# A change to a kernel

A Trainium2 kernel in raw Bass. Each change is traced through the code before it is run; then its result is given, and at the end why.

## The inputs

From the reference program:

~~~python
kernel_name = 'mk_adj_resnorm_d1_adj_r2_20b569'
_drawn_inputs = setup_inputs
def setup_inputs(seed: int=0):
    np.random.seed(seed)
    _w = jnp.asarray
    def _rec_inputs():
        import jax
        import jax.numpy as jnp
        _gk = jax.random.key(seed)
        x = 0.0002141 + 1 * jax.random.normal(jax.random.fold_in(_gk, 1), (8192, 128), jnp.float32)
        _a = jax.random.bernoulli(jax.random.fold_in(_gk, 2), 0.000976562, (8192, 8192))
        _a = jnp.logical_or(_a, jnp.swapaxes(_a, -1, -2))
        _a = jnp.logical_or(_a, jnp.eye(8192, dtype=bool))
        adj = _a.astype(jnp.int32)
        return (x, adj)
    x, adj = _rec_inputs()
    def _L0_gnn_setup():
        import jax, jax.numpy as jnp
        import numpy as np
        N, IN_DIM, OUT_DIM, K = (3072, 128, 32, 4)
        NEG_SLOPE = 0.2
        key = jax.random.key(seed)
        k1, k2, k3, k4 = jax.random.split(key, 4)
        h = jax.random.normal(k1, (N, IN_DIM), dtype=jnp.float32)
        adj = jax.random.randint(k2, (N, N), 0, 2, dtype=jnp.int32)
        W = jax.random.normal(k3, (OUT_DIM * K, IN_DIM), dtype=jnp.float32) * (1.414 / np.sqrt(IN_DIM))
        a = jax.random.normal(k4, (K, 2 * OUT_DIM), dtype=jnp.float32) * (1.414 / np.sqrt(OUT_DIM))
        return {'h': h, 'adj': adj, 'W': W, 'a': a}
    _L0_gnn_all = _L0_gnn_setup()
    _L0_gnn_in = {k: v for k, v in _L0_gnn_all.items() if k in ('W', 'a')}
    del _L0_gnn_all
    return {'x': x, 'adj': adj, 'L0_gnn_W': _L0_gnn_in['W'], 'L0_gnn_a': _L0_gnn_in['a']}
def setup_inputs(seed=0):
    import zlib
    import numpy as np
    out = dict(_drawn_inputs(seed))
    spreads = {}
    factors = {}
    for name, (base, spread) in spreads.items():
        noise = np.random.default_rng([zlib.crc32(name.encode()), seed]).standard_normal(out[name].shape)
        drawn = base * np.exp(spread * noise) if base else spread * noise
        out[name] = jnp.asarray(drawn.astype(out[name].dtype))
    for name, factor in factors.items():
        out[name] = (out[name] * factor).astype(out[name].dtype)
    return out
~~~

## The kernel

This version passes the check below.

~~~python
from contextlib import ExitStack
import concourse.bass as bass
from concourse import mybir
def gat_layernorm(nc, x, adj, W, a, out):
    fp32, bf16, fp16, i32 = mybir.dt.float32, mybir.dt.bfloat16, mybir.dt.float16, mybir.dt.int32
    ALU = mybir.AluOpType
    ACT = mybir.ActivationFunctionType
    AX = mybir.AxisListType
    P = 128
    N, D_IN = x.shape
    HEADS, D_OUT = a.shape[0], a.shape[1] // 2
    D_ALL = HEADS * D_OUT
    SLOPE, EPS = 0.2, 1e-5
    STEEP = 2.0 ** 40
    EXPONENT_BITS = 0x7F800000
    TINY = 1e-37
    IB = 4
    ROWS = IB * P
    GROUPS = N // ROWS
    JB = N // P
    TJ = 4
    OCT = 8
    OCTS = JB // OCT
    XT = N // ROWS
    NB = 4
    NM = 2 * NB
    HC = D_OUT + 1
    BP, FP = 3, 2
    BC, FC = BP * HC, FP * HC
    CH = BC + FC
    CHUNKS = IB * HEADS
    PER_BANK = 512 // CH
    BANKS = -(-CHUNKS // PER_BANK)
    DVE_BANKS = BANKS // 2
    ACT_BANKS = BANKS - DVE_BANKS
    USED = PER_BANK * CH
    ACT_HEADS = 3
    LIGHT = (2, 6)
    PC = D_ALL + 2 * HEADS
    ctx = ExitStack()
    with ctx:
        def sb(name, shape, dt):
            return ctx.enter_context(nc.sbuf_tensor(name, shape, dt))
        def sem(name):
            return ctx.enter_context(nc.semaphore(name))
        G_words = sb("G", [P, JB, HEADS * BC], bf16)
        G = G_words[:, :, :].rearrange("p j (h s c) -> p j h s c", h=HEADS, s=BP)
        F = sb("F", [P, JB, HEADS, FP, HC], fp16)
        M = sb("M", [P, JB, HEADS, FP, HC], fp16)
        s_all = sb("s_all", [P, 2, HEADS, ROWS], fp32)
        adj_t = sb("adj_t", [P, 2, IB, OCT * P], bf16)
        mask = sb("mask", [P, NM, ROWS], bf16)
        step = sb("step", [P, NB, ACT_HEADS, ROWS], bf16)
        T = sb("T", [P, NB, HEADS, ROWS], bf16)
        xr = sb("xr", [P, 2, IB, D_IN], fp32)
        res, y = xr[:, 0], xr[:, 1]
        T_words = T[:, :, :, :].rearrange("p n h r -> p (n h r)").bitcast(fp32)
        w_sb, identf, proj = T_words[:, 0:D_IN], T_words[:, D_IN:D_IN + P], T_words[:, D_IN + P:D_IN + P + PC]
        a_blk = sb("a_blk", [P, 2 * HEADS], fp32)
        identb = sb("identb", [P, P], bf16)
        zeros = sb("zeros", [P, 2], bf16)
        d_act = sb("d_act", [P, OCT, ACT_HEADS], fp32)
        d_dve = sb("d_dve", [P, OCT, 2], fp32)
        s_row = T_words[0:HEADS, 512:512 + 2 * ROWS].rearrange("p (n r) -> p n r", n=2)
        sd = sb("sd", [P, JB, 2 * HEADS], fp32)
        d_steep, d_neg = sd[:, :, 0:HEADS], sd[:, :, HEADS:2 * HEADS]
        Bv, Fv = (s_all[:, 1, h, 0:JB * HEADS].rearrange("p (j h) -> p j h", h=HEADS) for h in range(2))
        alpha = sb("alpha", [P, JB, HEADS], fp32)
        beta = sb("beta", [P, JB, HEADS], fp32)
        d_part = sb("d_part", [P, HEADS], fp32)
        d_max = sb("d_max", [P, HEADS], fp32)
        wh_part = sb("wh_part", [P, 2 * XT], fp32)
        wh_big = sb("wh_big", [P, 2], fp32)
        sigma = sb("sigma", [P, 2], fp32)
        late = sb("late", [P, CHUNKS * CH], fp32)
        wide = late[:, 0:2 * TJ * HEADS * 2 * HC].rearrange("p (n t h k c) -> p n t h k c", n=2, t=TJ, h=HEADS, k=2)
        xT = late[:, 0:2 * ROWS].rearrange("p (n r) -> p n r", n=2)
        acc_sb = late[:, :].rearrange("p (k c) -> p k c", c=CH)
        rden = sb("rden", [P, IB, HEADS], fp32)
        stats = sb("stats", [P, IB, 6], fp32)
        mv = sb("mv", [P, IB, 2], fp32)
        rstd = sb("rstd", [P, IB], fp32)
        eps_t = sb("eps_t", [P, 1], fp32)
        half_t = sb("half_t", [P, IB], fp32)
        Wh = G_words[:, :, :].bitcast(fp32)[:, :, 0:D_ALL]
        bank = [ctx.enter_context(nc.psum_tensor(f"bank{n}", [P, 512], fp32)) for n in range(8)]
        acc, tr, sp = bank[0:BANKS], bank[BANKS:8], bank[BANKS - 2:BANKS]
        trb = [t[:, :].bitcast(bf16) for t in tr]
        sT = nc.dram_tensor("sT_scratch", [HEADS, N], fp32, kind="Internal").ap()
        x_v = x.rearrange("(t b p) f -> t p b f", b=IB, p=P)
        o_v = out.rearrange("(t b p) f -> t p b f", b=IB, p=P)
        adj_v = adj.rearrange("(g b p) (c n) -> g c p b n", b=IB, p=P, n=OCT * P)
        sT_v = sT.rearrange("h (t n) -> t h n", n=ROWS)
        consts_set = sem("consts_set")
        w_loaded = sem("w_loaded")
        x_loaded = [sem(f"x_loaded{n}") for n in range(2)]
        xT_psum = sem("xT_psum")
        xT_copied = sem("xT_copied")
        wT_psum = sem("wT_psum")
        proj_set = sem("proj_set")
        wh_psum = sem("wh_psum")
        wh_copied = sem("wh_copied")
        s_copied = sem("s_copied")
        s_stored = sem("s_stored")
        s_loaded = [sem(f"s_loaded{n}") for n in range(2)]
        d_part_set = sem("d_part_set")
        d_max_set = sem("d_max_set")
        args_set = sem("args_set")
        exps_set = sem("exps_set")
        wide_set = sem("wide_set")
        part_set = sem("part_set")
        f_set = sem("f_set")
        m_set = sem("m_set")
        rest1_set = sem("rest1_set")
        rest2_set = sem("rest2_set")
        adj_loaded = [sem(f"adj_loaded{n}") for n in range(2)]
        transposed = sem("transposed")
        mask_set = sem("mask_set")
        step_pool_set = sem("step_pool_set")
        step_set = sem("step_set")
        d_act_set = sem("d_act_set")
        d_dve_set = sem("d_dve_set")
        T_dve = sem("T_dve")
        T_act = sem("T_act")
        T_pool = sem("T_pool")
        early_done = sem("early_done")
        block_done = sem("block_done")
        acc_done = sem("acc_done")
        acc_dve = sem("acc_dve")
        acc_act = sem("acc_act")
        res_loaded = sem("res_loaded")
        top_set = sem("top_set")
        sums_set = sem("sums_set")
        var_set = sem("var_set")
        rstd_set = sem("rstd_set")
        y_set = sem("y_set")
        stored = sem("stored")
        dve_chain = sem("dve_chain")
        def chunks_of(b):
            return min(PER_BANK, CHUNKS - b * PER_BANK)
        def counts(eng, q, n):
            return [q + k + 1 if isinstance(q, int) else eng.snap(q + k + 1) for k in range(n)]
        block = ctx.enter_context(nc.Block())
        LEAD = NB
        def done(n):
            return n + LEAD
        @block.sync
        def _(sync):
            sync.sem_inc(stored, 16 * LEAD)
            sync.sem_inc(s_stored, 16 * LEAD)
            sync.dma_start(w_sb, W[:, :]).then_inc(w_loaded, 16)
            sync.wait_ge(consts_set, 1)
            for h in range(HEADS):
                for side in range(2):
                    sync.dma_start(a_blk[h * D_OUT:(h + 1) * D_OUT, side * HEADS + h:side * HEADS + h + 1],
                                   a[h:h + 1, side * D_OUT:(side + 1) * D_OUT].rearrange("o n -> n o")
                                   ).then_inc(w_loaded, 16)
            def x_tile(t, n, waits):
                if waits:
                    sync.wait_ge(xT_psum, t - 1)
                sync.dma_start(xr[:, n], x_v[t]).then_inc(x_loaded[n], 16)
            def s_store(t, n):
                sync.wait_ge(s_copied, done(t + 1))
                sync.dma_start(sT_v[t], s_row[:, n]).then_inc(s_stored, 16)
            x_tile(0, 0, False)
            x_tile(1, 1, False)
            with sync.Fori(0, XT // 2 - 1) as u:
                t = 2 * u
                for n in range(2):
                    x_tile(t + n + 2, n, True)
                    s_store(t + n, n)
            for n in range(2):
                s_store(XT - 2 + n, n)
            sync.wait_ge(s_stored, 16 * done(XT))
            def load_s(g, n):
                src = sT_v[g].unsqueeze(0).to_broadcast([P, HEADS, ROWS])
                sync.dma_start(s_all[:, n], src).then_inc(s_loaded[n], 16)
            load_s(0, 0)
            def group(g, n, first=False, last=False):
                if not first:
                    sync.wait_ge(y_set, done(g))
                    sync.dma_start(o_v[g - 1], y).then_inc(stored, 16)
                else:
                    sync.wait_ge(part_set, done(3 * (JB // TJ)))
                if not last:
                    load_s(g + 1, 1 - n)
                sync.dma_start(res, x_v[g]).then_inc(res_loaded, 16)
            group(0, 0, first=True)
            with sync.Fori(0, GROUPS // 2 - 1) as u:
                g = 2 * u + 1
                group(g, 1)
                group(g + 1, 0)
            group(GROUPS - 1, 1, last=True)
            sync.wait_ge(y_set, done(GROUPS))
            sync.dma_start(o_v[GROUPS - 1], y).then_inc(stored, 16)
            sync.wait_ge(stored, 16 * done(GROUPS))
        @block.gpsimd
        def _(pool):
            pool.sem_inc(T_pool, LEAD)
            for n in range(2):
                nc.gpsimd.dma_start(adj_t[:, n], adj_v[0, n]).then_inc(adj_loaded[n], 16)
            nc.gpsimd.memset(a_blk[:, :], 0.0)
            nc.gpsimd.memset(zeros[:, :], 0.0)
            nc.gpsimd.memset(eps_t[:, :], EPS)
            nc.gpsimd.memset(half_t[:, :], -0.5)
            nc.gpsimd.memset(identb[:, :], 0.0)
            nc.gpsimd.memset(identf, 0.0).then_inc(consts_set, 1)
            pool.wait_ge(consts_set, 1)
            nc.gpsimd.affine_select(out=identb[:, :], in_=identb[:, :], compare_op=ALU.not_equal, fill=1.0,
                                    base=0, pattern=[[-1, P]], channel_multiplier=1).then_inc(consts_set, 1)
            nc.gpsimd.affine_select(out=identf, in_=identf, compare_op=ALU.not_equal, fill=1.0,
                                    base=0, pattern=[[-1, P]], channel_multiplier=1).then_inc(consts_set, 1)
            pool.wait_ge(d_part_set, 1)
            nc.gpsimd.partition_all_reduce(d_max[:, :], d_part[:, :], P, bass.bass_isa.ReduceOp.max).then_inc(d_max_set, 1)
            pool.wait_ge(d_part_set, 2)
            nc.gpsimd.partition_all_reduce(wh_big[:, 1:2], wh_big[:, 0:1], P, bass.bass_isa.ReduceOp.max).then_inc(d_max_set, 1)
            with pool.Fori(0, JB // TJ // 2) as u:
                m = 2 * u
                for n in range(2):
                    pool.wait_ge(part_set, done(3 * m + n + 3))
                    nc.gpsimd.tensor_tensor(wide[:, n, :, :, 0], wide[:, n, :, :, 0], G[:, bass.ds((m + n) * TJ, TJ), :, 1, :],
                                            ALU.subtract).then_inc(rest2_set, 1)
            def load_tile(g, c, t, n):
                pool.wait_ge(transposed, (t - 1) * OCT)
                nc.gpsimd.dma_start(adj_t[:, n], adj_v[g, c]).then_inc(adj_loaded[n], 16)
            def inverse_deviation(g):
                pool.wait_ge(var_set, g + 1)
                nc.gpsimd.tensor_tensor(rstd[:, :], mv[:, :, 1], half_t[:, :], ALU.pow).then_inc(rstd_set, 1)
            def add_parts(g):
                top, low = acc_sb[:, :, 0:HC], acc_sb[:, :, BC:BC + HC]
                pool.wait_ge(acc_act, done((g + 1) * ACT_BANKS))
                pool.wait_ge(acc_dve, done((g + 1) * DVE_BANKS))
                nc.gpsimd.tensor_tensor(top, top, acc_sb[:, :, HC:2 * HC], ALU.add).then_inc(top_set, 1)
                nc.gpsimd.tensor_tensor(low, low, acc_sb[:, :, BC + HC:CH], ALU.add)
                pool.wait_ge(top_set, g + 1)
                nc.gpsimd.tensor_tensor(top, top, acc_sb[:, :, 2 * HC:BC], ALU.add).then_inc(sums_set, 1)
            def octet(g, o, half, load=True, next_group=False, sums_of=None, rstd_of=None):
                if load:
                    g_next, o_next = (g + 1, 0) if next_group else (g, o + 1)
                    load_tile(g_next, o_next, g * OCTS + o + 1, 1 - half)
                nth = counts(pool, g * JB + o * OCT, OCT)
                for k in range(OCT):
                    pool.wait_ge(mask_set, nth[k])
                    pool.wait_ge(block_done if k in LIGHT else early_done, nth[k])
                    pool.wait_ge(step_pool_set, nth[k])
                    for h in range(2 if k in LIGHT else 1):
                        last = nc.gpsimd.tensor_tensor(T[:, k % NB, h], step[:, k % NB, h], mask[:, k % NM], ALU.mult)
                    last.then_inc(T_pool, 1)
                    if k == 3 and sums_of is not None:
                        add_parts(sums_of)
                    if k == 3 and rstd_of is not None:
                        inverse_deviation(rstd_of)
            def group(g, first=False, last=False):
                octet(g, 0, 0, load=not first, sums_of=None if first else g - 1)
                octet(g, 1, 1, rstd_of=None if first else g - 1)
                with pool.Fori(1, OCTS // 2 - 1) as u:
                    for half in range(2):
                        octet(g, 2 * u + half, half)
                octet(g, OCTS - 2, 0)
                octet(g, OCTS - 1, 1, load=not last, next_group=True)
            group(0, first=True)
            with pool.Fori(1, GROUPS - 1) as g:
                group(g)
            group(GROUPS - 1, last=True)
            add_parts(GROUPS - 1)
            inverse_deviation(GROUPS - 1)
        @block.scalar
        def _(act):
            for ready in (step_set, part_set, xT_copied, s_copied, acc_act):
                act.sem_inc(ready, LEAD)
            act.wait_ge(wT_psum, 1)
            nc.scalar.copy(proj, sp[0][:, 0:PC]).then_inc(proj_set, 1)
            with act.Fori(0, XT // 2) as u:
                t = 2 * u
                for n in range(2):
                    act.wait_ge(xT_psum, t + n + 1)
                    if n == 0:
                        act.wait_ge(wh_psum, done(t))
                    nc.scalar.copy(xT[:, n], tr[n][:, :]).then_inc(xT_copied, 1)
                for n in range(2):
                    act.wait_ge(wh_psum, done(t + n + 1))
                    act.wait_ge(s_stored, 16 * done(t))
                    nc.scalar.copy(s_row[:, n], sp[n][0:HEADS, :]).then_inc(s_copied, 1)
            act.wait_ge(args_set, 1)
            nc.scalar.activation(Bv[:, :, :], Bv[:, :, :], ACT.Exp)
            nc.scalar.activation(Fv[:, :, :], Fv[:, :, :], ACT.Exp, scale=SLOPE)
            nc.scalar.activation(alpha[:, :, :], alpha[:, :, :], ACT.Exp)
            nc.scalar.activation(beta[:, :, :], beta[:, :, :], ACT.Exp).then_inc(exps_set, 1)
            with act.Fori(0, JB // TJ // 2) as u:
                m = 2 * u
                for part, ready in ((0, wide_set), (1, rest1_set), (2, rest2_set)):
                    for n in range(2):
                        act.wait_ge(ready, m + n + 1)
                        blk = bass.ds((m + n) * TJ, TJ)
                        last = nc.scalar.copy(G[:, blk, :, part, :], wide[:, n, :, :, 0])
                        if part == 0:
                            last = nc.scalar.activation(F[:, blk, :, 0, :], wide[:, n, :, :, 1], ACT.Copy,
                                                        scale=sigma[:, 0:1])
                        last.then_inc(part_set, 1)
            def octet(g, o, n, after_first=None):
                nth = counts(act, g * JB + o * OCT, OCT)
                act.wait_ge(step_set, nth[0] + (LEAD - 1))
                nc.scalar.copy(d_act[:, :, :], d_steep[:, bass.ds(o * OCT, OCT), 0:ACT_HEADS]).then_inc(d_act_set, 1)
                act.wait_ge(d_act_set, g * OCTS + o + 1)
                for k in range(OCT):
                    act.wait_ge(T_act, nth[k])
                    act.wait_ge(T_pool, nth[k])
                    heads = ACT_HEADS - (k in LIGHT)
                    for h in range(heads):
                        last = nc.scalar.activation(step[:, k % NB, h], s_all[:, n, h], ACT.Sigmoid, scale=STEEP,
                                                    bias=d_act[:, k, h:h + 1])
                        if h == (k in LIGHT):
                            last.then_inc(step_pool_set, 1)
                        elif h == (0 if k in LIGHT else heads - 1):
                            last.then_inc(step_set, 1)
                    if k == 0 and after_first is not None:
                        take_sums(after_first)
            def take_sums(g):
                act.wait_ge(acc_done, g + 1)
                act.wait_ge(y_set, done(g))
                for b in range(DVE_BANKS, BANKS):
                    n_ch = chunks_of(b)
                    nc.scalar.copy(late[:, b * USED:b * USED + n_ch * CH], acc[b][:, 0:n_ch * CH]).then_inc(acc_act, 1)
            def group(g, n, first=False):
                act.wait_ge(s_loaded[n], 8 * (g + 2 - n))
                octet(g, 0, n, None if first else g - 1)
                with act.Fori(1, OCTS) as o:
                    octet(g, o, n)
            group(0, 0, first=True)
            with act.Fori(0, GROUPS // 2 - 1) as u:
                g = 2 * u + 1
                group(g, 1)
                group(g + 1, 0)
            group(GROUPS - 1, 1)
            take_sums(GROUPS - 1)
        @block.vector
        def _(dve):
            links = [0]
            def link(ins):
                links[0] += 1
                ins.then_inc(dve_chain, 1)
                return links[0]
            for ready in (T_act, T_dve, wh_copied, acc_dve, y_set):
                dve.sem_inc(ready, LEAD)
            with dve.Fori(0, XT // 2) as u:
                t = 2 * u
                for n in range(2):
                    dve.wait_ge(wh_psum, done(t + n + 1))
                    for half in range(2):
                        src = acc[2 * n + half][:, 0:2 * PC].rearrange("p (b c) -> p b c", b=2)
                        blk = bass.ds((t + n) * IB + 2 * half, 2)
                        nc.vector.tensor_copy(Wh[:, blk, :], src[:, :, 0:D_ALL])
                        nc.vector.tensor_reduce(wh_part[:, bass.ds(2 * (t + n) + half, 1)], src[:, :, 0:D_ALL], AX.XY,
                                                ALU.max, apply_absolute_value=True)
                        nc.vector.tensor_copy(sd[:, blk, :], src[:, :, D_ALL:PC]).then_inc(wh_copied, 1)
            dve.wait_ge(wh_copied, done(2 * XT))
            s_c, d_c = sd[:, :, 0:HEADS], sd[:, :, HEADS:2 * HEADS]
            nc.vector.tensor_reduce(d_part[:, :], d_c.rearrange("p j h -> p h j"), AX.X, ALU.max).then_inc(d_part_set, 1)
            dve.wait_ge(dve_chain, link(nc.vector.tensor_reduce(wh_big[:, 0:1], wh_part[:, :], AX.X, ALU.max)))
            nc.vector.tensor_scalar(wh_big[:, 0:1], wh_big[:, 0:1], 1.0, None, ALU.max).then_inc(d_part_set, 1)
            dve.wait_ge(d_max_set, 1)
            D_b = d_max[:, :].unsqueeze(1).to_broadcast([P, JB, HEADS])
            nc.vector.tensor_tensor(Bv[:, :, :], d_c, D_b, ALU.subtract)
            nc.vector.tensor_tensor(Fv[:, :, :], d_c, D_b, ALU.subtract)
            dve.wait_ge(dve_chain, link(nc.vector.tensor_tensor(alpha[:, :, :], s_c, D_b, ALU.add)))
            dve.wait_ge(dve_chain, link(nc.vector.scalar_tensor_tensor(
                beta[:, :, :], alpha[:, :, :], SLOPE, alpha[:, :, :], ALU.mult, ALU.max)))
            zs = late[:, 0:JB * HEADS].rearrange("p (j h) -> p j h", h=HEADS)
            dve.wait_ge(dve_chain, link(nc.vector.tensor_tensor(zs, alpha[:, :, :], beta[:, :, :], ALU.subtract)))
            dve.wait_ge(dve_chain, link(nc.vector.scalar_tensor_tensor(
                beta[:, :, :], alpha[:, :, :], SLOPE, beta[:, :, :], ALU.mult, ALU.subtract)))
            dve.wait_ge(dve_chain, link(nc.vector.tensor_scalar(d_steep, d_neg, STEEP, None, ALU.mult)))
            nc.vector.tensor_scalar(d_neg, d_neg, -1.0, None, ALU.mult)
            nc.vector.tensor_copy(alpha[:, :, :], zs).then_inc(args_set, 1)
            dve.wait_ge(d_max_set, 2)
            dve.wait_ge(dve_chain, link(nc.vector.tensor_scalar(
                sigma[:, 0:1].bitcast(i32), wh_big[:, 1:2].bitcast(i32), EXPONENT_BITS, None, ALU.bitwise_and)))
            dve.wait_ge(dve_chain, link(nc.vector.tensor_scalar(sigma[:, 1:2], sigma[:, 0:1], 2.0 ** -14, None, ALU.mult)))
            dve.wait_ge(dve_chain, link(nc.vector.reciprocal(sigma[:, 0:1], sigma[:, 1:2])))
            dve.wait_ge(exps_set, 1)
            nc.vector.tensor_scalar(beta[:, :, :], beta[:, :, :], sigma[:, 1:2], -1.0, ALU.mult, ALU.mult)
            def weigh(m, n):
                blk = bass.ds((m + n) * TJ, TJ)
                wh = Wh[:, blk, :].rearrange("p j (h c) -> p j h c", h=HEADS)
                for k, v in enumerate((Bv, Fv)):
                    vb = v[:, blk, :]
                    nc.vector.tensor_copy(wide[:, n, :, :, k, D_OUT], vb)
                    last = nc.vector.tensor_tensor(wide[:, n, :, :, k, 0:D_OUT], wh,
                                                   vb.unsqueeze(3).to_broadcast([P, TJ, HEADS, D_OUT]), ALU.mult)
                last.then_inc(wide_set, 1)
            dve.wait_ge(args_set, 1)
            with dve.Fori(0, JB // TJ // 2) as u:
                m = 2 * u
                dve.wait_ge(part_set, done(3 * m))
                for n in range(2):
                    weigh(m, n)
                for n in range(2):
                    dve.wait_ge(part_set, done(3 * m + n + 1))
                    blk = bass.ds((m + n) * TJ, TJ)
                    for t in range(TJ):
                        last = nc.vector.scalar_tensor_tensor(
                            F[:, (m + n) * TJ + t, :, 1, :], wide[:, n, t, :, 1], sigma[:, 0:1],
                            F[:, (m + n) * TJ + t, :, 0, :], ALU.mult, ALU.subtract)
                    last.then_inc(f_set, 1)
                    nc.vector.tensor_tensor(wide[:, n, :, :, 0], wide[:, n, :, :, 0], G[:, blk, :, 0, :],
                                            ALU.subtract).then_inc(rest1_set, 1)
            dve.wait_ge(f_set, JB // TJ)
            nc.vector.tensor_scalar(M[:, :, :, :, :], F[:, :, :, :, :], -1.0, None, ALU.mult).then_inc(m_set, 1)
            def take_mask(k, nth):
                dve.wait_ge(transposed, nth)
                nc.vector.tensor_scalar(mask[:, k % NM], trb[k % 2][:, 0:ROWS], 0.0, None,
                                        ALU.not_equal).then_inc(mask_set, 1)
            def octet(g, o, n, ahead=True):
                nth = counts(dve, g * JB + o * OCT, OCT + 1)
                dve.wait_ge(T_dve, nth[0] + (LEAD - 1))
                nc.vector.tensor_copy(d_dve[:, :, :], d_neg[:, bass.ds(o * OCT, OCT), 2:HEADS]).then_inc(d_dve_set, 1)
                dve.wait_ge(d_dve_set, g * OCTS + o + 1)
                for k in range(OCT):
                    b = k % NB
                    dve.wait_ge(mask_set, nth[k])
                    dve.wait_ge(early_done, nth[k])
                    def whole(h):
                        return nc.vector.scalar_tensor_tensor(T[:, b, h], s_all[:, n, h], d_dve[:, k, h - 2:h - 1],
                                                              mask[:, k % NM], ALU.is_ge, ALU.mult)
                    whole(3).then_inc(T_dve, 1)
                    if k + 1 < OCT or ahead:
                        take_mask(k + 1, nth[k + 1])
                    dve.wait_ge(block_done, nth[k])
                    if k in LIGHT:
                        whole(2).then_inc(T_act, 1)
                    else:
                        dve.wait_ge(step_set, nth[k] + LEAD)
                        nc.vector.tensor_tensor(T[:, b, 1:ACT_HEADS], step[:, b, 1:ACT_HEADS],
                                                mask[:, k % NM].unsqueeze(1).to_broadcast([P, ACT_HEADS - 1, ROWS]),
                                                ALU.mult).then_inc(T_act, 1)
                    yield
            def finish(g):
                got = [0]
                def wait_last(ins):
                    got[0] += 1
                    ins.then_inc(dve_chain, 1)
                    dve.wait_ge(dve_chain, CHAIN0 + g * CHAIN_STEP + got[0])
                rows = bass.ds(g * IB, IB)
                def per_row(v, width):
                    return v.rearrange("p b h -> p (b h)").unsqueeze(2).to_broadcast([P, CHUNKS, width])
                top, low = acc_sb[:, :, 0:HC], acc_sb[:, :, BC:BC + HC]
                for _ in range(3):
                    yield
                dve.wait_ge(sums_set, g + 1)
                nc.vector.tensor_tensor(low, low, per_row(beta[:, rows, :], HC), ALU.mult)
                wait_last(nc.vector.tensor_tensor(top, top, per_row(alpha[:, rows, :], HC), ALU.mult))
                yield
                wait_last(nc.vector.tensor_tensor(top, top, low, ALU.add))
                yield
                wait_last(nc.vector.tensor_scalar(rden[:, :, :], top[:, :, D_OUT].rearrange("p (b h) -> p b h", h=HEADS),
                                                  TINY, None, ALU.max))
                wait_last(nc.vector.reciprocal(rden[:, :, :], rden[:, :, :]))
                dve.wait_ge(stored, 16 * done(g))
                wait_last(nc.vector.tensor_tensor(y.rearrange("p b (h c) -> p (b h) c", h=HEADS), top[:, :, 0:D_OUT],
                                                  per_row(rden[:, :, :], D_OUT), ALU.mult))
                yield
                dve.wait_ge(res_loaded, 16 * g + 16)
                wait_last(nc.vector.tensor_tensor(y, y, res, ALU.add))
                yield
                for b in range(IB):
                    last = nc.vector.bn_stats(stats[:, b], y[:, b])
                wait_last(last)
                yield
                for b in range(IB):
                    last = nc.vector.bn_aggr(mv[:, b], stats[:, b])
                wait_last(last)
                nc.vector.tensor_scalar(mv[:, :, 1], mv[:, :, 1], EPS, None, ALU.add).then_inc(var_set, 1)
                yield
                yield
                dve.wait_ge(rstd_set, g + 1)
                for b in range(IB):
                    last = nc.vector.tensor_scalar(y[:, b], y[:, b], mv[:, b, 0:1], rstd[:, b:b + 1],
                                                   ALU.subtract, ALU.mult)
                last.then_inc(y_set, 1)
            CHAIN0, CHAIN_STEP = links[0], 8
            def take_sums(g):
                dve.wait_ge(acc_done, g + 1)
                for b in range(DVE_BANKS):
                    nc.vector.tensor_copy(late[:, b * USED:(b + 1) * USED], acc[b][:, 0:USED]).then_inc(acc_dve, 1)
            def group(g, n, first=False, last=False):
                dve.wait_ge(s_loaded[n], 8 * (g + 2 - n))
                steps = octet(g, 0, n)
                next(steps)
                if first:
                    for _ in steps:
                        pass
                else:
                    take_sums(g - 1)
                    closing = finish(g - 1)
                    for steps in (steps, octet(g, 1, n)):
                        for _ in steps:
                            next(closing, None)
                    for _ in closing:
                        pass
                with dve.Fori(1 if first else 2, OCTS - last) as o:
                    for _ in octet(g, o, n):
                        pass
                if last:
                    for _ in octet(g, OCTS - 1, n, ahead=False):
                        pass
            take_mask(0, 1)
            group(0, 0, first=True)
            with dve.Fori(0, GROUPS // 2 - 1) as u:
                g = 2 * u + 1
                group(g, 1)
                group(g + 1, 0)
            group(GROUPS - 1, 1, last=True)
            take_sums(GROUPS - 1)
            for _ in finish(GROUPS - 1):
                pass
        @block.tensor
        def _(pe):
            for ready in (early_done, block_done, wh_psum):
                pe.sem_inc(ready, LEAD)
            pe.wait_ge(consts_set, 3)
            pe.wait_ge(w_loaded, 16 * (1 + 2 * HEADS))
            nc.tensor.transpose(sp[0][:, 0:P], w_sb, identf)
            nc.tensor.matmul(sp[0][:, P:PC], w_sb, a_blk[:, :], start=True, stop=True).then_inc(wT_psum, 1)
            pe.wait_ge(proj_set, 1)
            with pe.Fori(0, XT // 2) as u:
                t = 2 * u
                for n in range(2):
                    pe.wait_ge(x_loaded[n], 8 * t + 16)
                    pe.wait_ge(xT_copied, done(t))
                    for b in range(IB):
                        last = nc.tensor.transpose(tr[n][:, b * P:(b + 1) * P], xr[:, n, b], identf)
                    last.then_inc(xT_psum, 1)
                for n in range(2):
                    pe.wait_ge(xT_copied, done(t + n + 1))
                    if n == 0:
                        pe.wait_ge(wh_copied, done(2 * t))
                        pe.wait_ge(s_copied, done(t))
                    for b in range(IB):
                        nc.tensor.matmul(acc[2 * n + b // 2][:, (b % 2) * PC:(b % 2 + 1) * PC],
                                         xT[:, n, b * P:(b + 1) * P], proj, start=True, stop=True)
                    nc.tensor.matmul(sp[n][0:HEADS, :], proj[:, D_ALL:D_ALL + HEADS], xT[:, n],
                                     start=True, stop=True).then_inc(wh_psum, 1)
            def transpose_block(pair, half, k, nth=None):
                b = k % 2
                pair, half = (pair + 1, 0) if half and k >= OCT else (pair, half + k // OCT)
                if k % OCT == 0:
                    pe.wait_ge(adj_loaded[half], 16 * pair + 16)
                if nth is not None:
                    pe.wait_ge(mask_set, nth[k - 2])
                for r in range(IB):
                    last = nc.tensor.transpose(trb[b][:, r * P:(r + 1) * P],
                                               adj_t[:, half, r, k % OCT * P:(k % OCT + 1) * P], identb[:, :])
                last.then_inc(transposed, 1)
            G_flat = G_words[:, :, :].rearrange("p j c -> p (j c)")
            F_flat = F[:, :, :, :, :].rearrange("p j h s c -> p (j h s c)")
            M_flat = M[:, :, :, :, :].rearrange("p j h s c -> p (j h s c)")
            def chunk(r, h):
                n = r * HEADS + h
                return acc[n // PER_BANK], n % PER_BANK * CH
            def add_block(g_at, f_at, k, nth):
                b = k % NB
                def add(lhsT, flat, start, width, dst):
                    return nc.tensor.matmul(dst, lhsT, flat[:, bass.ds(start, width)], start=False, stop=False,
                                            skip_group_check=True)
                pe.wait_ge(mask_set, nth[k])
                for r in range(IB):
                    h = 0
                    while h < HEADS:
                        bank_h, col = chunk(r, h)
                        n = min(HEADS - h, PER_BANK - col // CH)
                        dst = bank_h[:, col:col + n * CH].rearrange("p (n c) -> p n c", c=CH)[:, :, BC:CH]
                        add(mask[:, k % NM, r * P:(r + 1) * P], M_flat, f_at + (k * HEADS + h) * FC, n * FC, dst)
                        h += n
                for heads, ready, free in (([3], T_dve, None),
                                           ([0, 1] if k in LIGHT else [0], T_pool, early_done),
                                           ([2] if k in LIGHT else [1, 2], T_act, block_done)):
                    pe.wait_ge(ready, nth[k] + LEAD)
                    for h in heads:
                        for flat, at, width, first in ((G_flat, g_at, BC, 0), (F_flat, f_at, FC, BC)):
                            for r in range(IB):
                                bank_h, col = chunk(r, h)
                                last = add(T[:, b, h, r * P:(r + 1) * P], flat, at + (k * HEADS + h) * width, width,
                                           bank_h[:, col + first:col + first + width])
                    if free is not None:
                        last.then_inc(free, 1)
            def octet(g, u, half, ahead=True):
                o, pair = 2 * u + half, g * (OCTS // 2) + u
                nth = counts(pe, g * JB + o * OCT, OCT)
                g_at, f_at = o * (OCT * HEADS * BC), o * (OCT * HEADS * FC)
                if not isinstance(o, int):
                    g_at, f_at = pe.snap(g_at), pe.snap(f_at)
                for k in range(OCT):
                    if k + 2 < OCT or ahead:
                        transpose_block(pair, half, k + 2, nth)
                    add_block(g_at, f_at, k, nth)
            def open_sums(g):
                pe.wait_ge(acc_dve, done(g * DVE_BANKS))
                pe.wait_ge(acc_act, done(g * ACT_BANKS))
                for b in range(BANKS):
                    nc.tensor.matmul(acc[b][:, USED:USED + 2], identb[:, :], zeros[:, :], start=True, stop=False,
                                     skip_group_check=True)
            def close_sums():
                for b in range(BANKS):
                    last = nc.tensor.matmul(acc[b][:, USED:USED + 2], identb[:, :], zeros[:, :], start=False, stop=True,
                                            skip_group_check=True)
                last.then_inc(acc_done, 1)
            pe.wait_ge(m_set, 1)
            pe.wait_ge(part_set, done(3 * (JB // TJ)))
            pe.wait_ge(s_copied, done(XT))
            for k in range(2):
                transpose_block(0, 0, k)
            with pe.Fori(0, GROUPS - 1) as g:
                open_sums(g)
                with pe.Fori(0, OCTS // 2) as u:
                    for half in range(2):
                        octet(g, u, half)
                close_sums()
            open_sums(GROUPS - 1)
            with pe.Fori(0, OCTS // 2 - 1) as u:
                for half in range(2):
                    octet(GROUPS - 1, u, half)
            for half in range(2):
                octet(GROUPS - 1, OCTS // 2 - 1, half, ahead=half == 0)
            close_sums()
_INS = ["x", "adj", "L0_gnn_W", "L0_gnn_a"]
def kernel(**inputs):
    import numpy as np
    import concourse.bacc as bacc
    from concourse.bass_utils import run_bass_kernel_spmd
    nc = bacc.Bacc("TRN2", target_bir_lowering=False, num_devices=1)
    arrays, args = {}, []
    for name in _INS:
        v = np.ascontiguousarray(inputs[name])
        arrays[f"in_{name}"] = v
        args.append(nc.dram_tensor(f"in_{name}", v.shape, mybir.dt.from_np(v.dtype), kind="ExternalInput").ap())
    shape = inputs["x"].shape
    args.append(nc.dram_tensor("out", shape, mybir.dt.float32, kind="ExternalOutput").ap())
    gat_layernorm(nc, *args)
    r = run_bass_kernel_spmd(nc, [arrays], core_ids=[0])
    return r.results[0]["out"]
~~~

## The check

Each version is built for the chip and then run in the instruction-level simulator with its race detector on. The run must end, and the outputs must be finite and agree with the reference within bounds. A version can fail by a data race, a semaphore race, a deadlock, NaN or inf, wrong values, a read of memory that it has not written, or a refusal by the build. The simulator fills memory that was never written with NaN and refuses most reads of bytes that still belong to an earlier tile.

## Change 1, to the kernel above

~~~diff
--- before.py
+++ after.py
@@ -246,9 +246,9 @@
                     for h in range(2 if k in LIGHT else 1):
                         last = nc.gpsimd.tensor_tensor(T[:, k % NB, h], step[:, k % NB, h], mask[:, k % NM], ALU.mult)
                     last.then_inc(T_pool, 1)
-                    if k == 3 and sums_of is not None:
+                    if k == 5 and sums_of is not None:
                         add_parts(sums_of)
-                    if k == 3 and rstd_of is not None:
+                    if k == 5 and rstd_of is not None:
                         inverse_deviation(rstd_of)
             def group(g, first=False, last=False):
                 octet(g, 0, 0, load=not first, sums_of=None if first else g - 1)
@@ -297,7 +297,7 @@
                             last = nc.scalar.activation(F[:, blk, :, 0, :], wide[:, n, :, :, 1], ACT.Copy,
                                                         scale=sigma[:, 0:1])
                         last.then_inc(part_set, 1)
-            def octet(g, o, n, after_first=None):
+            def octet(g, o, n, sums_of=None):
                 nth = counts(act, g * JB + o * OCT, OCT)
                 act.wait_ge(step_set, nth[0] + (LEAD - 1))
                 nc.scalar.copy(d_act[:, :, :], d_steep[:, bass.ds(o * OCT, OCT), 0:ACT_HEADS]).then_inc(d_act_set, 1)
@@ -313,8 +313,8 @@
                             last.then_inc(step_pool_set, 1)
                         elif h == (0 if k in LIGHT else heads - 1):
                             last.then_inc(step_set, 1)
-                    if k == 0 and after_first is not None:
-                        take_sums(after_first)
+                    if k == 3 and sums_of is not None:
+                        take_sums(sums_of)
             def take_sums(g):
                 act.wait_ge(acc_done, g + 1)
                 act.wait_ge(y_set, done(g))
@@ -485,7 +485,8 @@
             def group(g, n, first=False, last=False):
                 dve.wait_ge(s_loaded[n], 8 * (g + 2 - n))
                 steps = octet(g, 0, n)
-                next(steps)
+                for _ in range(3):
+                    next(steps)
                 if first:
                     for _ in steps:
                         pass
@@ -557,7 +558,7 @@
             def chunk(r, h):
                 n = r * HEADS + h
                 return acc[n // PER_BANK], n % PER_BANK * CH
-            def add_block(g_at, f_at, k, nth):
+            def add_block(g_at, f_at, k, nth, opening=None):
                 b = k % NB
                 def add(lhsT, flat, start, width, dst):
                     return nc.tensor.matmul(dst, lhsT, flat[:, bass.ds(start, width)], start=False, stop=False,
@@ -567,6 +568,8 @@
                     h = 0
                     while h < HEADS:
                         bank_h, col = chunk(r, h)
+                        if opening is not None and col == 0:
+                            open_sums(opening, (r * HEADS + h) // PER_BANK)
                         n = min(HEADS - h, PER_BANK - col // CH)
                         dst = bank_h[:, col:col + n * CH].rearrange("p (n c) -> p n c", c=CH)[:, :, BC:CH]
                         add(mask[:, k % NM, r * P:(r + 1) * P], M_flat, f_at + (k * HEADS + h) * FC, n * FC, dst)
@@ -583,7 +586,7 @@
                                            bank_h[:, col + first:col + first + width])
                     if free is not None:
                         last.then_inc(free, 1)
-            def octet(g, u, half, ahead=True):
+            def octet(g, u, half, ahead=True, opening=False):
                 o, pair = 2 * u + half, g * (OCTS // 2) + u
                 nth = counts(pe, g * JB + o * OCT, OCT)
                 g_at, f_at = o * (OCT * HEADS * BC), o * (OCT * HEADS * FC)
@@ -592,13 +595,14 @@
                 for k in range(OCT):
                     if k + 2 < OCT or ahead:
                         transpose_block(pair, half, k + 2, nth)
-                    add_block(g_at, f_at, k, nth)
-            def open_sums(g):
-                pe.wait_ge(acc_dve, done(g * DVE_BANKS))
-                pe.wait_ge(acc_act, done(g * ACT_BANKS))
-                for b in range(BANKS):
-                    nc.tensor.matmul(acc[b][:, USED:USED + 2], identb[:, :], zeros[:, :], start=True, stop=False,
-                                     skip_group_check=True)
+                    add_block(g_at, f_at, k, nth, g if opening and k == 0 else None)
+            def open_sums(g, b):
+                if b < DVE_BANKS:
+                    pe.wait_ge(acc_dve, done(g * DVE_BANKS) - DVE_BANKS + 1 + b)
+                else:
+                    pe.wait_ge(acc_act, done(g * ACT_BANKS) - ACT_BANKS + 1 + b - DVE_BANKS)
+                nc.tensor.matmul(acc[b][:, USED:USED + 2], identb[:, :], zeros[:, :], start=True, stop=False,
+                                 skip_group_check=True)
             def close_sums():
                 for b in range(BANKS):
                     last = nc.tensor.matmul(acc[b][:, USED:USED + 2], identb[:, :], zeros[:, :], start=False, stop=True,
@@ -609,19 +613,19 @@
             pe.wait_ge(s_copied, done(XT))
             for k in range(2):
                 transpose_block(0, 0, k)
-            with pe.Fori(0, GROUPS - 1) as g:
-                open_sums(g)
-                with pe.Fori(0, OCTS // 2) as u:
+            def group(g, last=False):
+                for half in range(2):
+                    octet(g, 0, half, opening=half == 0)
+                with pe.Fori(1, OCTS // 2 - last) as u:
                     for half in range(2):
                         octet(g, u, half)
+                if last:
+                    for half in range(2):
+                        octet(g, OCTS // 2 - 1, half, ahead=half == 0)
                 close_sums()
-            open_sums(GROUPS - 1)
-            with pe.Fori(0, OCTS // 2 - 1) as u:
-                for half in range(2):
-                    octet(GROUPS - 1, u, half)
-            for half in range(2):
-                octet(GROUPS - 1, OCTS // 2 - 1, half, ahead=half == 0)
-            close_sums()
+            with pe.Fori(0, GROUPS - 1) as g:
+                group(g)
+            group(GROUPS - 1, last=True)
 _INS = ["x", "adj", "L0_gnn_W", "L0_gnn_a"]
 def kernel(**inputs):
     import numpy as np
~~~

### Trace

1. Hunks in the diff's order.
- Pool `octet`: `add_parts` and `inverse_deviation` move from after `k == 3` to after `k == 5`; semaphores `acc_act`, `acc_dve`, `sums_set`, `var_set`, `rstd_set`.
- ACT `octet`: the parameter is renamed, and `take_sums` moves from after `k == 0` to after `k == 3`; banks 3 to 5, `acc_act`, `late`.
- DVE `group`: three `next(steps)` before `take_sums(g - 1)` instead of one; `acc_dve`, `mask_set`, `transposed`, banks 0 to 2.
- PE `add_block`: new `opening`, with `open_sums(opening, bank)` inside the `M_flat` loop.
- PE `octet`: new `opening`, passed on only at k = 0.
- PE `open_sums(g, b)`: one bank, with a wait of its own.
- PE driver: `group` peels the first pair of octets and replaces the two loops.

2. Constants: HEADS 4, HC 33, BC 99, FC 66, CH 165, CHUNKS 16, PER_BANK 3, BANKS 6, DVE_BANKS 3, ACT_BANKS 3, USED 495, JB 64, OCT 8, OCTS 8, GROUPS 16, LEAD 4. Let q = 64g be the first block of group g.

3. Is every bank opened before its first accumulation? The `M_flat` loop at k = 0 gives r = 0: chunk 0 (bank 0, col 0, opens 0, n = 3), then chunk 3 (bank 1, col 0, opens 1, n = 1). r = 1: chunk 4 (bank 1, col 165, n = 2), chunk 6 (opens 2, n = 2). r = 2: chunk 8 (bank 2, col 330, n = 1), chunk 9 (opens 3, n = 3). r = 3: chunk 12 (opens 4, n = 3), chunk 15 (opens 5). Each bank's opener directly precedes its first add. The opener has `start=True`, and the Trainium skill's PSUM page says such a matmul clears the written bits of the whole 2 KiB bank over the quadrants it writes; matmuls are said to land in issue order. The T adds come after the whole loop. This closes at `if opening is not None and col == 0`.

4. Are the per-bank counts right? For b < 3 the wait is `done(g * DVE_BANKS) - DVE_BANKS + 1 + b` = 3g + 2 + b. `acc_dve` starts at 4 and rises three per group; after bank b of group g - 1 it is 4 + 3(g - 1) + b + 1 = 3g + 2 + b. These match. For g = 0 the waits are 2, 3, 4 against a start of 4, so they pass. For g = 1 they are 5, 6, 7, met by `take_sums(0)`. For g = 15 they are 47, 48, 49, met by `take_sums(14)`. The ACT form gives the same numbers for banks 3 to 5. The counts are right.

5. Does the PE driver keep the block sequence? For g < 15, u = 0 is peeled and the loop runs `Fori(1, 4)`. For the last group, u = 0 is peeled, the loop runs `Fori(1, 3)`, and u = 3 is peeled with `ahead=half == 0`. Eight octets each, with `close_sums()` after them. The sequence holds.

6. The new place of the opening raises an ordering question: which transposes does PE issue before it can stall at `open_sums(g, 0)`? PE `octet` at k = 0 runs `transpose_block(pair, half, k + 2, nth)`, then `add_block`. Two blocks are transposed before the group: the initial `for k in range(2)` for g = 0, and k = 6 and 7 of the previous octet (`ahead` true) afterwards. So before the stall, blocks q, q + 1 and q + 2 are transposed, and `transposed` = q + 3. Block q + 3 is transposed at k = 1, behind all of `add_block` for k = 0 in PE's stream, and so behind the opening.

7. How far does DVE go before `take_sums(g - 1)`? It runs `for _ in range(3): next(steps)`. One trip of the generator holds `whole(3)`, then `take_mask(k + 1, nth[k + 1])`, then the T_act part, then `yield`. `take_mask` begins with `dve.wait_ge(transposed, nth)`, with nth[j] = q + j + 1.
- Trip k = 0: waits `transposed` >= q + 2. Present before the group.
- Trip k = 1: waits `transposed` >= q + 3. Given by PE at k = 0, whose own `mask_set` wait is nth[0] = q + 1, met by the mask taken in the previous octet (or by `take_mask(0, 1)`).
- Trip k = 2: waits `transposed` >= q + 4. This needs block q + 3, which PE issues only at k = 1.

8. Does that third trip close a cycle? Take g = 1, q = 64. PE has `transposed` = 67 and enters `add_block` at k = 0. `pe.wait_ge(mask_set, nth[k])` asks for 65 and passes. Then r = 0, h = 0 calls `open_sums(1, 0)`, waiting `acc_dve` >= 5. `acc_dve` is 4, since only the initial `sem_inc` has touched it. The sole producer is `nc.vector.tensor_copy(late[...], acc[b]...).then_inc(acc_dve, 1)` in DVE's `take_sums`, which for group 0 follows the third `next(steps)`. DVE in that step waits `transposed` >= 68, and the sole producer is PE's `last.then_inc(transposed, 1)` for block 67, behind `open_sums(1, 0)`. Each waits on the other.

9. Could anything else break the cycle? The waits stand in each engine's own stream, and the Trainium skill states that VectorE's queue is strict FIFO and that PE only pulls weight loads ahead, with matmuls in program order. A transpose is a matmul, so block 67's increment cannot pass the stalled opening. No other engine increments `transposed` or `acc_dve`.

10. Does DVE really reach that wait, or stop earlier? The other waits of trips k = 0 to 2 are `early_done` and `block_done` >= q + k + 1. Both start at 4, so they need blocks up to q - 2, all from group 0. `step_set` >= q + k + 5 needs ACT's step for that block; ACT now runs k = 0 to 3 before its `take_sums`, and waits `T_act` and `T_pool` >= nth[k], meaning block q + k - 4. These all advance. Either way DVE cannot pass the wait for 68.

11. Does group 0 survive? With g = 0, `open_sums(0, b)` passes on the initial counts and `first=True` skips `take_sums`. The build's generated loops hold no obstacle up to there; the stall is met at the first octet of group 1.

12. The remaining moves. Before the change, `take_sums` came after one trip, whose wait was q + 2 and already met. ACT's `take_sums` after k = 3 waits `acc_done` >= g and needs blocks up to q - 1 for its steps, so it is independent of the opening. Pool's k = 5 needs mask q + 5, taken by DVE at k = 4; DVE first waits `sums_set` in the fourth closing step, after k = 6, so Pool is ahead. In the second octet DVE reaches `var_set` after k = 3 and waits `rstd_set` after k = 5, while Pool's `inverse_deviation` after k = 5 needs mask 5 from DVE's k = 4. These close.

13. Weighing. The bank openings and their counts are sound, and the Pool and ACT moves fit. One fault stands, and it is certain on every schedule: DVE needs block q + 3 transposed before it empties bank 0, while PE needs bank 0 emptied before it transposes block q + 3. The forecast is a hang at the start of group 1, with PE at `acc_dve` >= 5 and DVE at `transposed` >= 68.

Verdict before the run: it deadlocks (chance of passing: 3 in 100).

### Result

The version deadlocked.

~~~text
DeadlockException: Deadlock detected!
simulate(): machine quiescent with 14 timeline(s) still parked — deadlock:
  Core 0: DVE waits for PE, PE waits for DVE.
  The program has branches, so an instruction said to be still to come may never run.
  Core 0: DVE is stuck at I-2475 (TensorScalarPtr, kernel.py:411): transposed (Sem126) is 67 and must be >= 68. PE I-3607 (Matmult, kernel.py:552) adds 1 on each pass of its loop, and PE is stuck in that loop at I-3614; 77 more instructions would add to it.
  Core 0: PE is stuck at I-3614 (Matmult, kernel.py:604): acc_dve (Sem138) is 4 and must be >= 5. DVE I-2479 (TensorCopy, kernel.py:484) would add 1, but comes 2 instructions after
~~~

## Trying a fix

Steps 7 and 8 found this fault: DVE waits for `transposed` >= 68 while it is 67, and PE, at `open_sums(1, 0)`, waits for `acc_dve` >= 5 while it is 4. The repair must drain the banks before the third trip.

~~~diff
--- before.py
+++ after.py
@@ -486,5 +486,5 @@
                 dve.wait_ge(s_loaded[n], 8 * (g + 2 - n))
                 steps = octet(g, 0, n)
-                for _ in range(3):
+                for _ in range(2):
                     next(steps)
                 if first:
~~~

Two trips need `transposed` >= q + 3, which PE reaches before opening bank 0. The closing steps come one block earlier: DVE waits for `sums_set` after k = 5, having taken masks 5 and 6, and for `rstd_set` after k = 4 of the second octet, having taken mask 5. Pool's k = 5 needs PE only through block q + 1, so both close. The remaining risk is a race at the per-bank opening that the deadlock hid; the counts match, so it is small. Chance of passing: 91 in 100.

The patched version passed the check.

The run confirms that the cycle is gone and that no race showed behind it; the patched version was not run on a chip. The patch cures the fault and gives up one of the three trips ahead of DVE's drain. "The repair must drain the banks before the third trip" is too strong: PE could instead transpose block q + 3 before opening. "Pool's k = 5 needs PE only through block q + 1" omits mask q + 5, which needs PE's transpose at k = 3.

## Why change 1 failed

The deciding rule comes from the code and the message: a wait cannot be met by an instruction that stands behind it in a cycle of in-order streams. In the starting kernel `next(steps)` ran once before the drain, and the transposes that PE had issued before its opening already covered that trip's wait.

A chip would likely hang too (not run): the Trainium skill's TensorE page calls VectorE's queue strict FIFO and keeps matmuls in program order.

The trace in hindsight. Steps 6 to 8 decided it, and both stuck engines in the message bear them out.

Step 10 is false in two points. It lists `step_set` >= q + k + 5 among the waits of "trips k = 0 to 2". Trip k = 2 is in `LIGHT = (2, 6)` and takes `whole(2)` with no `step_set` wait, so that wait stands only at k = 0 and 1. It also names `early_done` and `block_done` as the other waits and leaves out `mask_set` >= nth[k] in each trip and the `T_dve` and `d_dve_set` waits before the first, which DVE's own earlier instructions meet. The finding does not rest on either.

The bank-opening counts of step 4 and the Pool and ACT moves of step 12 also stand in the patched version, where the closing steps named in step 12 come one block earlier.

To carry over. When one engine's wait for a drain moves, or the drain in another engine's stream moves behind more trips, count the look-ahead issued before the wait and compare it with the highest count that the trips before the drain wait for.
